# Filler transposes on the TensorEngine across its idle gaps, and separate Exp and Relu semaphores in the decoder MLP hand-off

A Trainium2 kernel in raw Bass, reviewed for correctness before it was run.

## The reference

~~~python
import numpy as np
import jax
import jax.numpy as jnp
def _softmax(x, axis=-1):
    return jax.nn.softmax(x, axis=axis)
def _gelu(x):
    return jax.nn.gelu(x, approximate=True)
def _silu(x):
    return jax.nn.silu(x)
def _sigmoid(x):
    return jax.nn.sigmoid(x)
def _layernorm(x, axis=-1, eps=1e-05):
    m = jnp.mean(x, axis=axis, keepdims=True)
    v = jnp.var(x, axis=axis, keepdims=True)
    return (x - m) / jnp.sqrt(v + eps)
def _scatter_add(tgt, idx, src, axis=0):
    return tgt.at[idx].add(src)
def _segment_sum(src, seg, n):
    return jax.ops.segment_sum(src, seg, n)
kernel_name = 'mk_adj_preln_d2_adj_r2_8a24e9'
def setup_inputs(seed: int=0):
    np.random.seed(seed)
    _w = jnp.asarray
    def _rec_inputs():
        import jax
        import jax.numpy as jnp
        _gk = jax.random.key(seed)
        x = -0.0002928 + 1 * jax.random.normal(jax.random.fold_in(_gk, 1), (2048, 256), jnp.float32)
        _w = (1.0 + jnp.arange(2048, dtype=jnp.float32)) ** (-0.5)
        _w = _w / _w.mean()
        _pij = jnp.clip(0.00195312 * _w[:, None] * _w[None, :], 0.0, 1.0)
        _a = jax.random.uniform(jax.random.fold_in(_gk, 2), (2048, 2048)) < _pij
        _a = jnp.logical_or(_a, jnp.swapaxes(_a, -1, -2))
        _a = jnp.logical_or(_a, jnp.eye(2048, dtype=bool))
        _af = _a.astype(jnp.float32)
        _af = _af * jax.random.uniform(jax.random.fold_in(_gk, 3), (2048, 2048), jnp.float32, 0.05, 5.41998)
        adj = _af
        return (x, adj)
    x, adj = _rec_inputs()
    def _L0_gnn_setup():
        import jax, jax.numpy as jnp
        import numpy as np
        N = 4096
        D = 256
        key = jax.random.key(seed)
        ks = jax.random.split(key, 6)
        s = 1.0 / np.sqrt(D)
        return {'x': jax.random.normal(ks[0], (N, D), jnp.float32), 'spatial_encoding': jax.random.normal(ks[1], (N, N), jnp.float32), 'edge_encoding': jax.random.normal(ks[2], (N, N), jnp.float32), 'Wq': jax.random.normal(ks[3], (D, D), jnp.float32) * s, 'bq': jnp.zeros((D,), jnp.float32), 'Wk': jax.random.normal(ks[4], (D, D), jnp.float32) * s, 'bk': jnp.zeros((D,), jnp.float32), 'Wv': jax.random.normal(ks[5], (D, D), jnp.float32) * s, 'bv': jnp.zeros((D,), jnp.float32)}
    _L0_gnn_all = _L0_gnn_setup()
    _L0_gnn_in = {k: v for k, v in _L0_gnn_all.items() if k in ('Wq', 'bq', 'Wk', 'bk', 'Wv', 'bv')}
    del _L0_gnn_all
    def _L1_gnn_setup():
        import jax, jax.numpy as jnp
        import numpy as np
        N, F, H = (1536, 256, 4)
        D = F // H
        ALPHA = 0.5
        EPS = 1e-06
        def _batchnorm(x, gamma, beta):
            m = jnp.mean(x, axis=0)
            v = jnp.var(x, axis=0)
            return (x - m) * jax.lax.rsqrt(v + EPS) * gamma + beta
        def _masked_softmax(scores, mask):
            s = jnp.where(mask, scores, -jnp.inf)
            att = jax.nn.softmax(s, axis=-1)
            return jnp.where(mask, att, 0.0)
        def _mlp_block(x, Wm, bm, g, b):
            h = jax.nn.elu(x @ Wm.T + bm) + x
            return _batchnorm(h, g, b)
        key = jax.random.key(seed)
        ks = jax.random.split(key, 12)
        X = jax.random.normal(ks[0], (N, F), dtype=jnp.float32)
        eye = jnp.eye(N, dtype=jnp.float32)
        local = (jax.random.uniform(ks[1], (N, N)) < 32.0 / N).astype(jnp.float32)
        local = jnp.clip(local + eye, 0.0, 1.0)
        longr = (jax.random.uniform(ks[2], (N, N)) < 16.0 / N).astype(jnp.float32)
        longr = jnp.clip(longr + eye, 0.0, 1.0)
        W = jax.random.normal(ks[3], (H, D, D), dtype=jnp.float32) * 0.1
        V = jax.random.normal(ks[4], (H, 2, D, 1), dtype=jnp.float32) * 0.1
        return {'X': X, 'local_pattern': local, 'long_range_pattern': longr, 'W': W, 'V': V, 'enc_bn_gamma': jnp.ones((F,), jnp.float32), 'enc_bn_beta': jnp.zeros((F,), jnp.float32), 'enc_mlp_W': jax.random.normal(ks[5], (F, F), dtype=jnp.float32) * 0.02, 'enc_mlp_b': jnp.zeros((F,), jnp.float32), 'enc_mlp_bn_gamma': jnp.ones((F,), jnp.float32), 'enc_mlp_bn_beta': jnp.zeros((F,), jnp.float32), 'dec_mlp_W': jax.random.normal(ks[6], (F, F), dtype=jnp.float32) * 0.02, 'dec_mlp_b': jnp.zeros((F,), jnp.float32), 'dec_mlp_bn_gamma': jnp.ones((F,), jnp.float32), 'dec_mlp_bn_beta': jnp.zeros((F,), jnp.float32)}
    _L1_gnn_all = _L1_gnn_setup()
    _L1_gnn_in = {k: v for k, v in _L1_gnn_all.items() if k in ('W', 'V', 'enc_bn_gamma', 'enc_bn_beta', 'enc_mlp_W', 'enc_mlp_b', 'enc_mlp_bn_gamma', 'enc_mlp_bn_beta', 'dec_mlp_W', 'dec_mlp_b', 'dec_mlp_bn_gamma', 'dec_mlp_bn_beta')}
    del _L1_gnn_all
    return {'x': x, 'adj': adj, 'L0_gnn_Wq': _L0_gnn_in['Wq'], 'L0_gnn_bq': _L0_gnn_in['bq'], 'L0_gnn_Wk': _L0_gnn_in['Wk'], 'L0_gnn_bk': _L0_gnn_in['bk'], 'L0_gnn_Wv': _L0_gnn_in['Wv'], 'L0_gnn_bv': _L0_gnn_in['bv'], 'L1_gnn_W': _L1_gnn_in['W'], 'L1_gnn_V': _L1_gnn_in['V'], 'L1_gnn_enc_bn_gamma': _L1_gnn_in['enc_bn_gamma'], 'L1_gnn_enc_bn_beta': _L1_gnn_in['enc_bn_beta'], 'L1_gnn_enc_mlp_W': _L1_gnn_in['enc_mlp_W'], 'L1_gnn_enc_mlp_b': _L1_gnn_in['enc_mlp_b'], 'L1_gnn_enc_mlp_bn_gamma': _L1_gnn_in['enc_mlp_bn_gamma'], 'L1_gnn_enc_mlp_bn_beta': _L1_gnn_in['enc_mlp_bn_beta'], 'L1_gnn_dec_mlp_W': _L1_gnn_in['dec_mlp_W'], 'L1_gnn_dec_mlp_b': _L1_gnn_in['dec_mlp_b'], 'L1_gnn_dec_mlp_bn_gamma': _L1_gnn_in['dec_mlp_bn_gamma'], 'L1_gnn_dec_mlp_bn_beta': _L1_gnn_in['dec_mlp_bn_beta']}
def reference(x, adj, L0_gnn_Wq, L0_gnn_bq, L0_gnn_Wk, L0_gnn_bk, L0_gnn_Wv, L0_gnn_bv, L1_gnn_W, L1_gnn_V, L1_gnn_enc_bn_gamma, L1_gnn_enc_bn_beta, L1_gnn_enc_mlp_W, L1_gnn_enc_mlp_b, L1_gnn_enc_mlp_bn_gamma, L1_gnn_enc_mlp_bn_beta, L1_gnn_dec_mlp_W, L1_gnn_dec_mlp_b, L1_gnn_dec_mlp_bn_gamma, L1_gnn_dec_mlp_bn_beta):
    import jax
    import jax.numpy as jnp
    def _L0_gnn_ref(x, spatial_encoding, edge_encoding, Wq, bq, Wk, bk, Wv, bv):
        import jax, jax.numpy as jnp
        import numpy as np
        N = 4096
        D = 256
        q = x @ Wq.T + bq
        k = x @ Wk.T + bk
        v = x @ Wv.T + bv
        scale = 1.0 / jnp.sqrt(jnp.asarray(q.shape[-1], q.dtype))
        a = q @ k.T * scale + spatial_encoding + edge_encoding
        attn = jax.nn.softmax(a, axis=-1)
        return attn @ v
    def _L1_gnn_ref(X, local_pattern, long_range_pattern, W, V, enc_bn_gamma, enc_bn_beta, enc_mlp_W, enc_mlp_b, enc_mlp_bn_gamma, enc_mlp_bn_beta, dec_mlp_W, dec_mlp_b, dec_mlp_bn_gamma, dec_mlp_bn_beta):
        import jax, jax.numpy as jnp
        import numpy as np
        N, F, H = (1536, 256, 4)
        D = F // H
        ALPHA = 0.5
        EPS = 1e-06
        def _batchnorm(x, gamma, beta):
            m = jnp.mean(x, axis=0)
            v = jnp.var(x, axis=0)
            return (x - m) * jax.lax.rsqrt(v + EPS) * gamma + beta
        def _masked_softmax(scores, mask):
            s = jnp.where(mask, scores, -jnp.inf)
            att = jax.nn.softmax(s, axis=-1)
            return jnp.where(mask, att, 0.0)
        def _mlp_block(x, Wm, bm, g, b):
            h = jax.nn.elu(x @ Wm.T + bm) + x
            return _batchnorm(h, g, b)
        n = X.shape[0]
        Xh = X.reshape(n, H, D).transpose(1, 0, 2)
        Xw = jnp.einsum('hnd,hde->hne', Xh, W)
        f1 = jnp.einsum('hnd,hd->hn', Xw, V[:, 0, :, 0])
        f2 = jnp.einsum('hnd,hd->hn', Xw, V[:, 1, :, 0])
        sig = jax.nn.sigmoid(f1[:, :, None] + f2[:, None, :])
        lmask = (local_pattern != 0)[None]
        gmask = (long_range_pattern != 0)[None]
        local_att = _masked_softmax(local_pattern[None] * sig, lmask)
        long_att = _masked_softmax(long_range_pattern[None] * sig, gmask)
        att = ALPHA * long_att + (1.0 - ALPHA) * local_att
        Xa = jnp.einsum('hij,hjd->hid', att, Xw)
        Xc = Xa.transpose(1, 0, 2).reshape(n, F)
        Xn = _batchnorm(Xc, enc_bn_gamma, enc_bn_beta)
        emb = _mlp_block(Xn, enc_mlp_W, enc_mlp_b, enc_mlp_bn_gamma, enc_mlp_bn_beta)
        Yh = emb.reshape(n, H, D).transpose(1, 0, 2)
        Y = jnp.einsum('hij,hjd->hid', att, Yh)
        Y = jnp.einsum('hnd,hed->hne', Y, W)
        Yc = Y.transpose(1, 0, 2).reshape(n, F)
        Yc = jax.nn.elu(Yc)
        out = _mlp_block(Yc, dec_mlp_W, dec_mlp_b, dec_mlp_bn_gamma, dec_mlp_bn_beta)
        return out
    h = jnp.maximum(_layernorm(x, axis=-1), 0.0)
    x = x + _L0_gnn_ref(h, adj, adj, L0_gnn_Wq, L0_gnn_bq, L0_gnn_Wk, L0_gnn_bk, L0_gnn_Wv, L0_gnn_bv)
    h = jnp.maximum(_layernorm(x, axis=-1), 0.0)
    x = x + _L1_gnn_ref(h, adj, adj, L1_gnn_W, L1_gnn_V, L1_gnn_enc_bn_gamma, L1_gnn_enc_bn_beta, L1_gnn_enc_mlp_W, L1_gnn_enc_mlp_b, L1_gnn_enc_mlp_bn_gamma, L1_gnn_enc_mlp_bn_beta, L1_gnn_dec_mlp_W, L1_gnn_dec_mlp_b, L1_gnn_dec_mlp_bn_gamma, L1_gnn_dec_mlp_bn_beta)
    return x
_drawn_inputs = setup_inputs
def setup_inputs(seed=0):
    import zlib
    import numpy as np
    out = dict(_drawn_inputs(seed))
    spreads = {'L0_gnn_bq': (0.0, 0.644),
     'L0_gnn_bk': (0.0, 0.8),
     'L0_gnn_bv': (0.0, 0.1),
     'L1_gnn_enc_bn_gamma': (1.0, 0.2),
     'L1_gnn_enc_bn_beta': (0.0, 0.8),
     'L1_gnn_enc_mlp_b': (0.0, 0.8),
     'L1_gnn_enc_mlp_bn_gamma': (1.0, 0.2),
     'L1_gnn_enc_mlp_bn_beta': (0.0, 0.55),
     'L1_gnn_dec_mlp_b': (0.0, 0.8),
     'L1_gnn_dec_mlp_bn_gamma': (1.0, 0.2),
     'L1_gnn_dec_mlp_bn_beta': (0.0, 0.1)}
    factors = {}
    for name, (base, spread) in spreads.items():
        noise = np.random.default_rng([zlib.crc32(name.encode()), seed]).standard_normal(out[name].shape)
        drawn = base * np.exp(spread * noise) if base else spread * noise
        out[name] = jnp.asarray(drawn.astype(out[name].dtype))
    for name, factor in factors.items():
        out[name] = (out[name] * factor).astype(out[name].dtype)
    return out
~~~

## The kernel before

This version passed the check below.

Parts that the change does not touch are left out, as marked.

~~~python
from contextlib import ExitStack
import concourse.bass as bass
from concourse import mybir
ALU = mybir.AluOpType
ACT = mybir.ActivationFunctionType
AX_X = mybir.AxisListType.X
F32 = mybir.dt.float32
F32R = mybir.dt.float32r
P = 128
KIB = 1024
BIG = 1.0e36
ROW_FLOOR = -1.0e27
ABOVE_ONE = 1.0 + 2.0 ** -23
LN_EPS = 1e-5
BN_EPS = 1e-6
BQ, BK, ENC_G, ENC_B, EMLP_B, EMLP_G, EMLP_BETA, DMLP_B, DMLP_G, DMLP_BETA = range(10)
def build(nc, x, adj, wqT, wkT, wvT, bv, cols, w_head, w_headT, v_head, enc_wT, dec_wT, out):
    N, D = x.shape
    H, E, _ = w_head.shape
    T = N // P
    KC = D // P
    CH = 512
    NCH = N // CH
    TPC = CH // P
    assert E * H == D and KC == 2 and H == 4 and T == 16
    adjm_dram = nc.dram_tensor("adjm_dram", [N, N], F32)
    att_dram = nc.dram_tensor("att_dram", [T * H, P, N], F32)
    with ExitStack() as ctx:
        def small(name, shape, dt=F32):
            return ctx.enter_context(nc.sbuf_tensor(name, shape, dt))
        def sem(name):
            return ctx.enter_context(nc.semaphore(name))
        ident = small("ident", [P, P])
        vec = small("vec", [P, 10, KC])
        bq_s = small("bq_s", [P, KC])
        neg_half = small("neg_half", [P, T])
# ... lines 37 to 69 left out
        h2T = scratch[:, 2].rearrange("p (c n) -> p c n", c=KC)
        yt, yc, e1, e2, r2 = [scratch[:, n].rearrange("p (c n) -> p c n", c=KC) for n in range(5)]
        base = 16 * KIB
        def at(name, shape, kib, dt=F32):
# ... lines 74 to 102 left out
        bank0 = ctx.enter_context(nc.psum_tensor("bank0", [P, CH], F32))
        banks123 = ctx.enter_context(nc.psum_tensor("banks123", [P, 3, CH], F32))
        banks4567 = ctx.enter_context(nc.psum_tensor("banks4567", [P, 4, CH], F32))
# ... lines 106 to 165 left out
        eT_filled = sem("eT_filled")
        attA = sem("attA")
        attB = sem("attB")
        pair_done = sem("pair_done")
        att_out = [sem(f"att_out{h}") for h in range(H)]
        hval_ready = sem("hval_ready")
        hrec_ready = sem("hrec_ready")
        hinv_ready = sem("hinv_ready")
        rbT_filled = sem("rbT_filled")
        rb_ready = sem("rb_ready")
        xc_ready = sem("xc_ready")
        xc_stats = sem("xc_stats")
        bn_mv = sem("bn_mv")
        bn_ve = sem("bn_ve")
        bn_rs = sem("bn_rs")
        bn_a = sem("bn_a")
        bn_t = sem("bn_t")
        bn_b = sem("bn_b")
        xn0_ready = sem("xn0_ready")
        xn1_ready = sem("xn1_ready")
        z_done = sem("z_done")
        z_exp = sem("z_exp")
        z_relu = sem("z_relu")
        z_t = sem("z_t")
        hb_ready = sem("hb_ready")
        hb_stats = sem("hb_stats")
        embT_filled = sem("embT_filled")
        emb_act = sem("emb_act")
        ring_in = [[sem(f"ring_in{b}{c}") for c in range(KC)] for b in range(4)]
        y_done = sem("y_done")
        yb_ready = sem("yb_ready")
        ys_ready = sem("ys_ready")
        yt_ready = sem("yt_ready")
        yw_done = sem("yw_done")
        e1_ready = sem("e1_ready")
        t1_ready = sem("t1_ready")
        yc_ready = sem("yc_ready")
        zd_done = sem("zd_done")
        zd_exp = sem("zd_exp")
        t2_ready = sem("t2_ready")
        hd_ready = sem("hd_ready")
        hd_stats = sem("hd_stats")
        hdn0_ready = sem("hdn0_ready")
        hdn1_ready = sem("hdn1_ready")
        oT_filled = sem("oT_filled")
        o_ready = sem("o_ready")
        out_stored = sem("out_stored")
        waits_apart = [sem(f"waits_apart{n}") for n in range(2)]
        block = ctx.enter_context(nc.Block())
        def wait(eng, s, value):
            if not isinstance(value, int) or value > 0:
                eng.wait_ge(s, value)
        def wait_apart(eng, s, value):
            if isinstance(value, int):
                wait(eng, s, value)
            else:
                eng.wait_ge(s, value).then_inc(waits_apart[eng is nc.vector], 1)
        def tile_no(i, count=T):
            if isinstance(i, int):
                return i
            return nc.s_assert_within(i, 0, count - 1, skip_runtime_bounds_check_because="the loop's count is fixed")
        def tile_cols(i):
            return bass.ds(tile_no(i) * P, P)
        def tile_row(i):
            return bass.ds(tile_no(i), 1)
        def loads(i, b):
            return 8 * i + (8 if b else 16)
        F2_PARTS = [(h, g) for g in range(NCH) for h in range(H)]
        F2_ACT = [n for n in range(H * NCH) if n < 6 or n % 2 == 0]
        F2_DVE = [n for n in range(H * NCH) if n not in F2_ACT]
        F2_EARLY = H * (NCH - 1)
        PROJ = [(which, f) for which in range(2) for f in range(KC)] + [(2, t) for t in range(TPC)]
        NP = len(PROJ)
        PROJ_BANKS = (0, 1, 2, 3, 6, 7)
        N_WEIGHT_DMAS = 3 + 1 + 1
        @block.sync
        def _(sp):
            for g in range(NCH):
                sp.dma_start(x_sb[:, TPC * g:TPC * (g + 1)],
                             x[g * CH:(g + 1) * CH, :].rearrange("(t p) d -> p t d", p=P)).then_inc(x_in[g], 16)
                if g == 0:
                    for n, w in enumerate((wqT, wkT, wvT)):
                        sp.dma_start(wqkv[:, n], w.rearrange("(c p) d -> p c d", p=P)).then_inc(weights_in, 16)
                    sp.dma_start(vec[:], cols).then_inc(weights_in, 16)
                    sp.dma_start(bvb[:], bv.partition_broadcast(P)).then_inc(weights_in, 16)
            for k in range(2):
# ... lines 252 to 324 left out
        def _(pool):
# ... lines 326 to 328 left out
            pool.memset(neg_half[:], -0.5).then_inc(const_ready, 1)
            pool.memset(ident[:], 0.0).then_inc(const_ready, 1)
            pool.wait_ge(const_ready, 2)
            pool.affine_select(out=ident[:], in_=ident[:], compare_op=ALU.not_equal, fill=1.0,
                               base=0, pattern=[[-1, P]], channel_multiplier=1).then_inc(const_ready, 1)
            for g in range(NCH):
# ... lines 335 to 338 left out
            for g in range(NCH):
                gs = slice(TPC * g, TPC * (g + 1))
                pool.wait_ge(hn_all_ready, TPC * (g + 1))
                pool.tensor_tensor(x_sb[:, gs], x_sb[:, gs], bvb[:].unsqueeze(1).broadcast_to([P, TPC, D]),
                                   ALU.add).then_inc(bv_added, 1)
            def copy_q(k, b):
                pool.tensor_copy(qcur[:, b], qhl[:, :, tile_cols(k)]).then_inc(qcur_ready, 1)
# ... lines 346 to 369 left out
            def sigmoid(i, h):
                wait_apart(pool, tanh_ready, H * i + h + 1)
                pool.tensor_scalar(eb[:, h], eb[:, h], ABOVE_ONE, 0.5, ALU.add, ALU.mult).then_inc(sig_ready, 1)
            def negate_max(i, b, h):
                wait_apart(pool, hmax_ready, H * i + h + 1)
# ... lines 375 to 396 left out
        def _(act):
            act.wait_ge(weights_in, 16 * N_WEIGHT_DMAS)
            act.activation(bq_s[:], vec[:, BQ], ACT.Copy, scale=1.0 / 32).then_inc(bq_ready, 1)
            for which in range(3):
                act.activation(whl[:, which, 0:KC], wqkv[:, which], ACT.Copy,
                               scale=1.0 / 32 if which == 0 else 1.0).then_inc(w_headed, 1)
            def relu_head(g):
                for c in range(KC):
                    act.wait_ge(hT_filled, KC * g + c + 1)
                    wait(act, proj_done, NP * (g - 1))
                    act.activation(hT[:, g % 2, c], bank[4 + c][:], ACT.Relu).then_inc(hT_headed, 1)
            def proj_head(m):
                g, (which, f) = m // NP, PROJ[m % NP]
                src = bank[PROJ_BANKS[m % 6]]
                act.wait_ge(proj_done, m + 1)
                if which < 2:
                    act.activation((qhl, khl)[which][:, f, g * CH:(g + 1) * CH], src, ACT.Identity,
                                   bias=(bq_s, vec[:, BK])[which][:, f:f + 1]).then_inc(proj_headed, 1)
                else:
                    act.activation(vhl[:, TPC * g + f, 0:D], src[:, 0:D], ACT.Copy).then_inc(proj_headed, 1)
# ... lines 417 to 422 left out
            def probs(k, b):
                act.wait_ge(negm_ready, k + 1)
                act.activation(sc[:, b], sc[:, b], ACT.Exp, bias=negm[:, b:b + 1],
                               accum_out=rsum[:, b:b + 1]).then_inc(probs_ready, 1)
            def head(k, g):
# ... lines 428 to 431 left out
            def relu_hnT(k):
                act.wait_ge(hnT_filled, k + 1)
                act.activation(h2T, bank[7][:, 0:D].rearrange("p (c n) -> p c n", c=KC), ACT.Relu
                               ).then_inc(h2T_ready, 1)
            def copy_xw(k):
# ... lines 437 to 471 left out
            def tanh(i, b, h):
                if h == 0:
                    act.wait_ge(fcur_ready, i + 1)
                wait(act, eT_filled, 2 * (H * (i - 1) + h + 1))
                act.activation(eb[:, h], f2b[:, h], ACT.Tanh, bias=fcur[:, b, h:h + 1], scale=0.5
                               ).then_inc(tanh_ready, 1)
            def exp(i, b, h):
                act.wait_ge(hneg_ready, H * i + h + 1)
                act.activation(eb[:, h], eb[:, h], ACT.Exp, bias=hneg[:, b, h:h + 1],
                               accum_out=hsum[:, b, h:h + 1]).then_inc(exp_ready, 1)
            def copy_eT(i, h):
# ... lines 483 to 499 left out
                act.wait_ge(f2_dve, len([n for n in F2_DVE if n <= F2_EARLY + h]))
                if h < 2:
                    tanh(0, 0, h)
            tile_d(0, 0, first=True)
            tile_d(1, 1)
            tile_d(2, 0)
            with act.Fori(3, T - 1, 2) as i:
                tile_d(i, 1)
                tile_d(i + 1, 0)
            tile_d(T - 1, 1, last=True)
            copy_eT(T - 1, H - 1)
            act.wait_ge(bn_b, 1)
            for c in range(NCH):
                act.activation(xc[:, 1, c * CH:(c + 1) * CH], xc[:, 1, c * CH:(c + 1) * CH], ACT.Identity,
                               bias=bnb[:, 1:2], scale=bna[:, 1:2]).then_inc(xn1_ready, 1)
            def copy_emb(n):
                act.wait_ge(embT_filled, n + 1)
                act.activation(emb[:, 2 * n:2 * n + 2], bank[4 + n % 4].rearrange("p (t d) -> p t d", t=2),
                               ACT.Copy).then_inc(emb_act, 1)
            for n in range(KC * NCH):
                f = n % KC
                act.wait_ge(z_done, n + 1)
                wait(act, hb_ready, n - 1)
                act.activation(et[:, n % 2], bank[n % 4][:], ACT.Exp, bias=vec[:, EMLP_B, f:f + 1]
                               ).then_inc(z_exp, 1)
                act.activation(et[:, 2 + n % 2], bank[n % 4][:], ACT.Relu, bias=vec[:, EMLP_B, f:f + 1]
                               ).then_inc(z_relu, 1)
                if n >= 4:
                    copy_emb(n - 4)
            for n in range(4, T // 2):
                copy_emb(n)
            def elu_in(n):
                act.wait_ge(yw_done, n + 1)
                act.activation(e1, bank[2][:, 0:D].rearrange("p (c n) -> p c n", c=KC), ACT.Exp
                               ).then_inc(e1_ready, 1)
            def mlp_out(n):
                act.wait_ge(zd_done, n + 1)
                for f in range(KC):
                    act.activation(e2[:, f], bank[3][:, f * P:(f + 1) * P], ACT.Exp,
                                   bias=vec[:, DMLP_B, f:f + 1])
                    last = act.activation(r2[:, f], bank[3][:, f * P:(f + 1) * P], ACT.Relu,
                                          bias=vec[:, DMLP_B, f:f + 1])
                last.then_inc(zd_exp, 1)
            def step_f(n):
                wait(act, yc_ready, n - 1)
                elu_in(n - 1)
                wait(act, hd_ready, n - 1)
                mlp_out(n - 1)
            step_f(1)
            with act.Fori(2, T + 1) as n:
                step_f(n)
            act.wait_ge(bn_b, 3)
            for c in range(NCH):
                act.activation(hd[:, 1, c * CH:(c + 1) * CH], hd[:, 1, c * CH:(c + 1) * CH], ACT.Identity,
                               bias=bnb[:, 1:2], scale=bna[:, 1:2]).then_inc(hdn1_ready, 1)
        @block.tensor
        def _(pe):
            PRODUCTS = ((0, 0), (0, 1), (1, 0))
            def transpose_h(g):
                for c in range(KC):
                    wait(pe, hT_split, KC * (g - 1) + c + 1)
                    pe.wait_ge(hn_all_ready, TPC * (g + 1))
                    for t in range(TPC):
                        last = pe.transpose(bank[4 + c][:, t * P:(t + 1) * P],
                                            hn_all[:, TPC * g + t, c * P:(c + 1) * P], ident[:])
                    last.then_inc(hT_filled, 1)
            pe.wait_ge(const_ready, 3)
            transpose_h(0)
            pe.wait_ge(w_split, 3)
            for m in range(NP * NCH):
                g, (which, f) = m // NP, PROJ[m % NP]
                dst = bank[PROJ_BANKS[m % 6]]
                if m % NP == 0:
                    pe.wait_ge(hT_split, KC * (g + 1))
                wait(pe, proj_split, m - 5)
                for n, (a, z) in enumerate(PRODUCTS):
                    for c in range(KC):
                        if which < 2:
                            w, h = whl[:, which, KC * a + c, f * P:(f + 1) * P], hT[:, g % 2, KC * z + c]
                            last = pe.matmul(dst, w, h, start=(n == c == 0), stop=(n == 2 and c == KC - 1))
                        else:
                            h, w = hT[:, g % 2, KC * a + c, f * P:(f + 1) * P], whl[:, 2, KC * z + c]
                            last = pe.matmul(dst[:, 0:D], h, w, start=(n == c == 0), stop=(n == 2 and c == KC - 1))
                last.then_inc(proj_done, 1)
                if m % NP == 2 * KC - 1 and g + 1 < NCH:
                    transpose_h(g + 1)
            pe.wait_ge(heads_in, 16 * 3 * H)
            pe.wait_ge(proj_split, NP * NCH)
            for c in range(KC):
                last = pe.matmul(bank[7][:, 4 * c:4 * c + 4], wTbd[:, c], vbd[:, c])
            last.then_inc(wv_done, 1)
            def scores(k, b, chunks):
                pe.wait_ge(qcur_ready, k + 1)
                for n in chunks:
                    wait(pe, scores_used, NCH * (k - 1) + n + 1)
                    for c in range(KC):
                        for a, z in ((0, 0), (0, KC), (KC, 0)):
                            last = pe.matmul(bank[n][:], qcur[:, b, a + c], khl[:, z + c, n * CH:(n + 1) * CH],
                                             start=(c == 0 and a == z), stop=(c == KC - 1 and a > 0))
                    last.then_inc(scores_ready, 1)
            def transpose_probs(k, b, g):
                if g == 0:
                    pe.wait_ge(probs_ready, k + 1)
                wait(pe, probsT_rest, NCH * k + g - 1)
                for t in range(TPC):
                    last = pe.transpose(bank[4 + g % 2][:, t * P:(t + 1) * P],
                                        sc[:, b, g * CH + t * P:g * CH + (t + 1) * P], ident[:])
                last.then_inc(probsT_filled, 1)
            def attend(k, g):
# ... lines 609 to 624 left out
            def transpose_hn(k):
                pe.wait_ge(hn_ready, k + 1)
                wait(pe, xw_copied, 2 * k)
                for c in range(KC):
                    last = pe.transpose(bank[7][:, c * P:(c + 1) * P], hn[:, c * P:(c + 1) * P], ident[:])
                last.then_inc(hnT_filled, 1)
            def project_w(k):
# ... lines 632 to 665 left out
            def spread_f2(n):
# ... lines 667 to 672 left out
                for t in range(TPC):
                    last = pe.transpose(bank[n % 4][:, t * P:(t + 1) * P],
                                        fnat[:, TPC * g + t, 2 * h + 1:2 * h + 2].broadcast_to([P, P]), ident[:])
                last.then_inc(f2_filled, 1)
            pe.wait_ge(scores_used, NCH * T)
# ... lines 678 to 689 left out
            def transpose_e(i, h):
                pe.wait_ge(exp_ready, H * i + h + 1)
                u = H * i + h
                for n in range(NCH):
# ... lines 694 to 697 left out
                    for t in range(TPC):
                        j = TPC * n + t
                        last = pe.transpose(bank[n][:, t * P:(t + 1) * P], eb[:, h, j * P:(j + 1) * P], ident[:])
                    if n in (0, NCH - 1):
                        last.then_inc(eT_filled, 1)
# ... lines 703 to 710 left out
                        h = 2 * c + m
                        last = pe.matmul(bank[4 + KC * b + c][m * E:(m + 1) * E, 0:P],
                                         xw[:, j, h * E:(h + 1) * E], att[:, h, j * P:(j + 1) * P],
                                         start=(j == 0), stop=(j == T - 1))
                if half:
                    last.then_inc(pair_done, 1)
            def spread_rinv(i, b):
                pe.wait_ge(hinv_ready, i + 1)
                for c in range(KC):
                    pe.transpose(bank[4 + KC * b + c][:, P:2 * P],
                                 hinv[:, 2 * c:2 * c + 2].rearrange("p h e -> p (h e)"), ident[:]
                                 ).then_inc(rbT_filled, 1)
            def tile_d(i, b, first=False):
                if not first:
                    transpose_e(i - 1, 3)
                    attend_pair(i - 1, 1 - b, 0, 1)
                transpose_e(i, 0)
                if not first:
                    attend_pair(i - 1, 1 - b, 1, 0)
                transpose_e(i, 1)
                if not first:
                    attend_pair(i - 1, 1 - b, 1, 1)
                    spread_rinv(i - 1, 1 - b)
                transpose_e(i, 2)
                attend_pair(i, b, 0, 0)
            pe.wait_ge(f2_act, len(F2_ACT))
            pe.wait_ge(f2_dve, len(F2_DVE))
            tile_d(0, 0, first=True)
            tile_d(1, 1)
            tile_d(2, 0)
            with pe.Fori(3, T - 1, 2) as i:
                tile_d(i, 1)
                tile_d(i + 1, 0)
            tile_d(T - 1, 1)
            transpose_e(T - 1, 3)
            attend_pair(T - 1, 1, 0, 1)
            attend_pair(T - 1, 1, 1, 0)
            attend_pair(T - 1, 1, 1, 1)
            spread_rinv(T - 1, 1)
            pe.wait_ge(wmlp_in, 32)
            def mlp_enc(n):
                c, f = n // KC, n % KC
                pe.wait_ge(xn0_ready, c + 1)
                pe.wait_ge(xn1_ready, c + 1)
                wait(pe, z_relu, n - 3)
                for a in range(KC):
                    last = pe.matmul(bank[n % 4][:], wmlp[:, 0, a, f * P:(f + 1) * P],
                                     xc[:, a, c * CH:(c + 1) * CH], start=(a == 0), stop=(a == KC - 1))
                last.then_inc(z_done, 1)
            def transpose_emb(n):
                pe.wait_ge(hb_ready, KC * (2 * n // TPC + 1))
                wait(pe, emb_act, n - 3)
                for t in range(2):
                    for a in range(KC):
                        j = 2 * n + t
                        last = pe.transpose(bank[4 + n % 4][:, t * D + a * P:t * D + (a + 1) * P],
                                            hb[:, a, j * P:(j + 1) * P], ident[:])
                last.then_inc(embT_filled, 1)
            for n in range(KC * NCH):
                mlp_enc(n)
                if n >= 4:
                    transpose_emb(n - 4)
            for n in range(4, T // 2):
                transpose_emb(n)
            def attend_emb(n, src, c):
                wait(pe, yt_ready, KC * (n - 1) + c + 1)
                for j in range(T):
                    for m in range(2):
                        h = 2 * c + m
                        last = pe.matmul(bank[c][m * E:(m + 1) * E, 0:P], emb[:, j, h * E:(h + 1) * E],
                                         src[:, m, j * P:(j + 1) * P], start=(j == 0), stop=(j == T - 1))
                last.then_inc(y_done, 1)
            def times_w(n):
                pe.wait_ge(yt_ready, KC * (n + 1))
                wait(pe, yc_ready, n)
                for c in range(KC):
                    last = pe.matmul(bank[2][:, c * P:(c + 1) * P], wTbd[:, c], yt[:, c])
                last.then_inc(yw_done, 1)
            def mlp(n):
                pe.wait_ge(yc_ready, n + 1)
                wait(pe, zd_exp, n)
                for f in range(KC):
                    for a in range(KC):
                        last = pe.matmul(bank[3][:, f * P:(f + 1) * P], wmlp[:, 1, a, f * P:(f + 1) * P],
                                         yc[:, a], start=(a == 0), stop=(a == KC - 1))
                last.then_inc(zd_done, 1)
            pe.wait_ge(emb_act, T // 2)
            attend_emb(0, att[:, 0:2], 0)
            attend_emb(0, att[:, 2:4], 1)
            def step(n, b, loads):
                pe.wait_ge(ring_in[b][0], 16 * loads)
                attend_emb(n, ring[b][0], 0)
                times_w(n - 1)
                pe.wait_ge(ring_in[b][1], 16 * loads)
                attend_emb(n, ring[b][1], 1)
                mlp(n - 1)
            for b in range(1, 4):
                step(b, b, 1)
            with pe.Fori(1, T // 4) as r:
                for b in range(4):
                    step(4 * r + b, b, r + (1 if b else 0))
            times_w(T - 1)
            mlp(T - 1)
            for n in range(T // 2):
                c = 2 * n // TPC
                pe.wait_ge(hdn0_ready, c + 1)
                pe.wait_ge(hdn1_ready, c + 1)
                wait(pe, o_ready, n - 3)
                for t in range(2):
                    for a in range(KC):
                        j = 2 * n + t
                        last = pe.transpose(bank[4 + n % 4][:, t * D + a * P:t * D + (a + 1) * P],
                                            hd[:, a, j * P:(j + 1) * P], ident[:])
                last.then_inc(oT_filled, 1)
        @block.vector
        def _(dve):
            def row_stats(g):
                gs = slice(TPC * g, TPC * (g + 1))
                dve.wait_ge(x_in[g], 16)
                for t in range(TPC * g, TPC * (g + 1)):
                    dve.bn_stats(bnst[:, 0, t], x_sb[:, t]).then_inc(ln1_stats, 1)
                for t in range(TPC * g, TPC * (g + 1)):
                    dve.wait_ge(ln1_stats, t + 1)
                    dve.bn_aggr(mv1[:, t], bnst[:, 0, t]).then_inc(ln1_mv, 1)
                dve.wait_ge(ln1_mv, TPC * (g + 1))
                dve.tensor_scalar(veps[:, gs], mv1[:, gs, 1], LN_EPS, None, ALU.add).then_inc(ln1_veps, 1)
            def normalise_rows(g):
                dve.wait_ge(ln1_rstd, g + 1)
                for t in range(TPC * g, TPC * (g + 1)):
                    dve.tensor_scalar(hn_all[:, t], x_sb[:, t], mv1[:, t, 0:1], rstd1[:, t:t + 1],
                                      ALU.subtract, ALU.mult).then_inc(hn_all_ready, 1)
            def relu_rest(g):
                for c in range(KC):
                    dve.wait_ge(hT_headed, KC * g + c + 1)
                    dve.scalar_tensor_tensor(hT[:, g % 2, KC + c], bank[4 + c][:], 0.0,
                                             hT[:, g % 2, c].bitcast(F32), ALU.max, ALU.subtract
                                             ).then_inc(hT_split, 1)
            def proj_rest(m):
                g, (which, f) = m // NP, PROJ[m % NP]
                src = bank[PROJ_BANKS[m % 6]]
                dve.wait_ge(proj_headed, m + 1)
                if which < 2:
                    dst, cs = (qhl, khl)[which], slice(g * CH, (g + 1) * CH)
                    dve.scalar_tensor_tensor(dst[:, KC + f, cs], src, (bq_s, vec[:, BK])[which][:, f:f + 1],
                                             dst[:, f, cs].bitcast(F32), ALU.add, ALU.subtract
                                             ).then_inc(proj_split, 1)
                else:
# ... lines 858 to 885 left out
            def score_rows(k, b, n):
# ... lines 887 to 890 left out
                cs = slice(n * CH, (n + 1) * CH)
                dve.tensor_tensor_reduce(sc[:, b, cs], bank[n][:], adjt[:, b, cs], 2.0, -3.0e38, ALU.add,
                                         ALU.max, cmax[:, b, n:n + 1]).then_inc(scores_used, 1)
            def row_max(k, b):
# ... lines 895 to 909 left out
            def mask_add(k, b):
                dve.wait_ge(mask_ready, k + 1)
                dve.tensor_tensor(msk[:, b], msk[:, b], adjt[:, b], ALU.add).then_inc(masked, 1)
            def residual(k, b):
                row = x_sb[:, tile_row(k)].rearrange("p o d -> p (o d)")
                dve.wait_ge(pv_group, NCH * (k + 1))
                dve.reciprocal(rinv[:], rsum[:, b:b + 1]).then_inc(rinv_ready, 1)
                dve.wait_ge(rinv_ready, k + 1)
                dve.scalar_tensor_tensor(xt, bank[6][:, 0:D], rinv[:], row, ALU.mult, ALU.add
                                         ).then_inc(xt_ready, 1)
                dve.wait_ge(xt_ready, k + 1)
                dve.scalar_tensor_tensor(row, bank[6][:, D:2 * D], rinv[:], xt, ALU.mult, ALU.add
                                         ).then_inc(x1_ready, 1)
                wait_apart(dve, x1_ready, k + 1)
# ... lines 924 to 926 left out
                dve.wait_ge(ln2_mv, k + 1)
                dve.tensor_scalar(veps2[:], mv2[:, 1:2], LN_EPS, None, ALU.add).then_inc(ln2_veps, 1)
            def normalise(k):
                dve.wait_ge(ln2_rstd, k + 1)
# ... lines 931 to 966 left out
            for n in F2_DVE:
                h, g = F2_PARTS[n]
                dve.wait_ge(f2_filled, n + 1)
                dve.tensor_copy(f2b[:, h, g * CH:(g + 1) * CH], bank[n % 4]).then_inc(f2_dve, 1)
            def bias(i, b):
                wait(dve, tanh_ready, H * (i - 1))
                f1 = fnat[:, tile_row(i)].rearrange("p o (h k) -> p (o h) k", k=2)[:, :, 0]
# ... lines 974 to 1005 left out
            def tile_d(i, b, first=False, last=False):
                for h in range(H):
                    ahead = (i, b, h + 1) if h + 1 < H else (i + 1, 1 - b, 0)
                    more = h + 1 < H or not last
                    if h == 0 and not last:
                        bias(i + 1, 1 - b)
                    if more:
                        head_max(*ahead)
# ... lines 1014 to 1023 left out
            dve.wait_ge(xw_copied, 2 * T)
            bias(0, 0)
            head_max(0, 0, 0)
            tile_d(0, 0, first=True)
# ... lines 1028 to 1038 left out
            def bn_affine(n, parts, gamma, beta):
# ... lines 1040 to 1042 left out
                dve.wait_ge(bn_mv, KC * (n + 1))
                dve.tensor_scalar(bnve[:], bnmv[:, :, 1], BN_EPS, None, ALU.add).then_inc(bn_ve, 1)
                dve.wait_ge(bn_rs, n + 1)
                dve.tensor_tensor(bna[:], vec[:, gamma], bnrs[:], ALU.mult).then_inc(bn_a, 1)
                dve.wait_ge(bn_a, n + 1)
                dve.tensor_tensor(bnt[:], bnmv[:, :, 0], bna[:], ALU.mult).then_inc(bn_t, 1)
                dve.wait_ge(bn_t, n + 1)
                dve.tensor_tensor(bnb[:], vec[:, beta], bnt[:], ALU.subtract).then_inc(bn_b, 1)
                dve.wait_ge(bn_b, n + 1)
            def affine0(buf, done):
                for c in range(NCH):
                    cs = slice(c * CH, (c + 1) * CH)
                    dve.tensor_scalar(buf[:, 0, cs], buf[:, 0, cs], bna[:, 0:1], bnb[:, 0:1], ALU.mult,
                                      ALU.add).then_inc(done, 1)
            dve.wait_ge(xc_stats, KC * T)
            bn_affine(0, T, ENC_G, ENC_B)
# ... lines 1059 to 1062 left out
                dve.bn_stats(bnst[:, f, c], hb[:, f, c * CH:(c + 1) * CH]).then_inc(hb_stats, 1)
            for n in range(KC * NCH):
                f, c = n % KC, n // KC
                cs = slice(c * CH, (c + 1) * CH)
                dve.wait_ge(z_exp, n + 1)
                if f == 0:
                    dve.wait_ge(xn0_ready, c + 1)
                else:
                    dve.wait_ge(xn1_ready, c + 1)
                dve.scalar_tensor_tensor(et[:, 4 + n % 2], et[:, n % 2], 1.0, xc[:, f, cs], ALU.min, ALU.add
                                         ).then_inc(z_t, 1)
                if n > 0:
                    stats_hb(n - 1)
                dve.wait_ge(z_relu, n + 1)
                dve.wait_ge(z_t, n + 1)
                dve.scalar_tensor_tensor(hb[:, f, cs], et[:, 2 + n % 2], -1.0, et[:, 4 + n % 2], ALU.add,
                                         ALU.add).then_inc(hb_ready, 1)
            stats_hb(KC * NCH - 1)
            dve.wait_ge(hb_stats, KC * NCH)
            bn_affine(1, NCH, EMLP_G, EMLP_BETA)
            def scale_y(n, tile, c):
                wait(dve, yt_ready, KC * (n - 1) + c + 1)
                dve.tensor_scalar(yb[:, c], rb[:, c, tile_cols(tile)], 0.0, bnb[:, c:c + 1], ALU.is_gt, ALU.mult
                                  ).then_inc(yb_ready, 1)
                dve.wait_ge(y_done, KC * n + c + 1)
                wait(dve, yw_done, n)
                dve.tensor_tensor(yt[:, c], bank[c][:, 0:P], rb[:, c, tile_cols(tile)], ALU.mult
                                  ).then_inc(ys_ready, 1)
                dve.wait_ge(yb_ready, KC * n + c + 1)
                dve.wait_ge(ys_ready, KC * n + c + 1)
                dve.scalar_tensor_tensor(yt[:, c], yt[:, c], bna[:, c:c + 1], yb[:, c], ALU.mult, ALU.add
                                         ).then_inc(yt_ready, 1)
            def elu(n):
                dve.wait_ge(e1_ready, n + 1)
                dve.tensor_scalar(e1, e1, 1.0, -1.0, ALU.min, ALU.add).then_inc(t1_ready, 1)
                wait(dve, zd_done, n)
                dve.wait_ge(t1_ready, n + 1)
                dve.scalar_tensor_tensor(yc, bank[2][:, 0:D].rearrange("p (c n) -> p c n", c=KC), 0.0,
                                         e1, ALU.max, ALU.add).then_inc(yc_ready, 1)
            def mlp_out(n, tile):
                dve.wait_ge(zd_exp, n + 1)
                dve.scalar_tensor_tensor(e2, e2, 1.0, yc, ALU.min, ALU.add).then_inc(t2_ready, 1)
                dve.wait_ge(t2_ready, n + 1)
                dve.scalar_tensor_tensor(hd[:, :, tile_cols(tile)], r2, -1.0, e2, ALU.add, ALU.add
                                         ).then_inc(hd_ready, 1)
                dve.wait_ge(hd_ready, n + 1)
                for c in range(KC):
                    dve.bn_stats(bnst[:, c, tile_row(tile)].rearrange("p o s -> p (o s)"),
                                 hd[:, c, tile_cols(tile)]).then_inc(hd_stats, 1)
            scale_y(0, T - 1, 0)
            scale_y(0, T - 1, 1)
            def step_f(n, tile, before):
                scale_y(n, tile, 0)
                elu(n - 1)
                scale_y(n, tile, 1)
                mlp_out(n - 1, before)
            step_f(1, 0, T - 1)
            step_f(2, 1, 0)
            step_f(3, 2, 1)
            with dve.Fori(1, T // 4) as r:
                for b in range(4):
                    step_f(4 * r + b, 4 * r + b - 1, 4 * r + b - 2)
            elu(T - 1)
            mlp_out(T - 1, T - 2)
            dve.wait_ge(hd_stats, KC * T)
            bn_affine(2, T, DMLP_G, DMLP_BETA)
            affine0(hd, hdn0_ready)
            for n in range(T // 2):
                dve.wait_ge(oT_filled, n + 1)
                dve.tensor_tensor(ob[:, 2 * n:2 * n + 2], bank[4 + n % 4][:].rearrange("p (t d) -> p t d", t=2),
                                  x_sb[:, 2 * n:2 * n + 2], ALU.add).then_inc(o_ready, 1)
def kernel(**inputs):
    import numpy as np
    import concourse.bacc as bacc
    from concourse.bass_utils import run_bass_kernel_spmd
    a = {k: np.asarray(v) for k, v in inputs.items()}
    names = ["L0_gnn_bq", "L0_gnn_bk", "L1_gnn_enc_bn_gamma", "L1_gnn_enc_bn_beta", "L1_gnn_enc_mlp_b",
             "L1_gnn_enc_mlp_bn_gamma", "L1_gnn_enc_mlp_bn_beta", "L1_gnn_dec_mlp_b",
             "L1_gnn_dec_mlp_bn_gamma", "L1_gnn_dec_mlp_bn_beta"]
    arrays = {
        "x": a["x"],
        "adj": a["adj"],
        "wqT": a["L0_gnn_Wq"].T,
        "wkT": a["L0_gnn_Wk"].T,
        "wvT": a["L0_gnn_Wv"].T,
        "bv": a["L0_gnn_bv"],
        "cols": np.stack([a[n] for n in names]).reshape(len(names), -1, P).transpose(2, 0, 1),
        "w_head": a["L1_gnn_W"],
        "w_headT": a["L1_gnn_W"].transpose(0, 2, 1),
        "v_head": a["L1_gnn_V"][..., 0].transpose(0, 2, 1),
        "enc_wT": a["L1_gnn_enc_mlp_W"].T,
        "dec_wT": a["L1_gnn_dec_mlp_W"].T,
    }
    arrays = {f"in_{k}": np.ascontiguousarray(v) for k, v in arrays.items()}
    nc = bacc.Bacc("TRN2", target_bir_lowering=False, num_devices=1, dynamic_dma_scratch_size=KIB)
    args = [nc.dram_tensor(k, v.shape, mybir.dt.from_np(v.dtype), kind="ExternalInput").ap()
            for k, v in arrays.items()]
    out = nc.dram_tensor("out", a["x"].shape, mybir.dt.from_np(a["x"].dtype), kind="ExternalOutput").ap()
    build(nc, *args, out)
    r = run_bass_kernel_spmd(nc, [arrays], core_ids=[0])
    return r.results[0]["out"]
~~~

## The change

The change aims to keep the TensorEngine's clock from dropping while it waits on other engines. A helper, `keep_warm`, issues dummy identity transposes into PSUM bank 7 before and after the first `transpose_h`, after the last attention tile, and before the output transposes. In the decoder MLP, ScalarE now issues both Exps before both Relus and signals them on `zd_exp` and `zd_relu`. VectorE can then start its `min`/`add` step, now in `mlp_in`, while the Relus still run.

~~~diff
--- before.py
+++ after.py
@@ -201,8 +201,9 @@
         t1_ready = sem("t1_ready")
         yc_ready = sem("yc_ready")
         zd_done = sem("zd_done")
         zd_exp = sem("zd_exp")
+        zd_relu = sem("zd_relu")
         t2_ready = sem("t2_ready")
         hd_ready = sem("hd_ready")
         hd_stats = sem("hd_stats")
         hdn0_ready = sem("hdn0_ready")
@@ -535,12 +536,12 @@
             def mlp_out(n):
                 act.wait_ge(zd_done, n + 1)
                 for f in range(KC):
                     act.activation(e2[:, f], bank[3][:, f * P:(f + 1) * P], ACT.Exp,
-                                   bias=vec[:, DMLP_B, f:f + 1])
-                    last = act.activation(r2[:, f], bank[3][:, f * P:(f + 1) * P], ACT.Relu,
-                                          bias=vec[:, DMLP_B, f:f + 1])
-                last.then_inc(zd_exp, 1)
+                                   bias=vec[:, DMLP_B, f:f + 1]).then_inc(zd_exp, 1)
+                for f in range(KC):
+                    act.activation(r2[:, f], bank[3][:, f * P:(f + 1) * P], ACT.Relu,
+                                   bias=vec[:, DMLP_B, f:f + 1]).then_inc(zd_relu, 1)
             def step_f(n):
                 wait(act, yc_ready, n - 1)
                 elu_in(n - 1)
                 wait(act, hd_ready, n - 1)
@@ -553,8 +554,11 @@
                 act.activation(hd[:, 1, c * CH:(c + 1) * CH], hd[:, 1, c * CH:(c + 1) * CH], ACT.Identity,
                                bias=bnb[:, 1:2], scale=bna[:, 1:2]).then_inc(hdn1_ready, 1)
         @block.tensor
         def _(pe):
+            def keep_warm(count):
+                for _ in range(count):
+                    pe.transpose(bank[7][:, 0:P], ident[:], ident[:])
             PRODUCTS = ((0, 0), (0, 1), (1, 0))
             def transpose_h(g):
                 for c in range(KC):
                     wait(pe, hT_split, KC * (g - 1) + c + 1)
@@ -563,9 +567,11 @@
                         last = pe.transpose(bank[4 + c][:, t * P:(t + 1) * P],
                                             hn_all[:, TPC * g + t, c * P:(c + 1) * P], ident[:])
                     last.then_inc(hT_filled, 1)
             pe.wait_ge(const_ready, 3)
+            keep_warm(18)
             transpose_h(0)
+            keep_warm(8)
             pe.wait_ge(w_split, 3)
             for m in range(NP * NCH):
                 g, (which, f) = m // NP, PROJ[m % NP]
                 dst = bank[PROJ_BANKS[m % 6]]
@@ -746,8 +752,9 @@
             attend_pair(T - 1, 1, 0, 1)
             attend_pair(T - 1, 1, 1, 0)
             attend_pair(T - 1, 1, 1, 1)
             spread_rinv(T - 1, 1)
+            keep_warm(40)
             pe.wait_ge(wmlp_in, 32)
             def mlp_enc(n):
                 c, f = n // KC, n % KC
                 pe.wait_ge(xn0_ready, c + 1)
@@ -787,9 +794,9 @@
                     last = pe.matmul(bank[2][:, c * P:(c + 1) * P], wTbd[:, c], yt[:, c])
                 last.then_inc(yw_done, 1)
             def mlp(n):
                 pe.wait_ge(yc_ready, n + 1)
-                wait(pe, zd_exp, n)
+                wait(pe, zd_relu, KC * n)
                 for f in range(KC):
                     for a in range(KC):
                         last = pe.matmul(bank[3][:, f * P:(f + 1) * P], wmlp[:, 1, a, f * P:(f + 1) * P],
                                          yc[:, a], start=(a == 0), stop=(a == KC - 1))
@@ -810,8 +817,9 @@
                 for b in range(4):
                     step(4 * r + b, b, r + (1 if b else 0))
             times_w(T - 1)
             mlp(T - 1)
+            keep_warm(48)
             for n in range(T // 2):
                 c = 2 * n // TPC
                 pe.wait_ge(hdn0_ready, c + 1)
                 pe.wait_ge(hdn1_ready, c + 1)
@@ -1098,11 +1106,13 @@
                 wait(dve, zd_done, n)
                 dve.wait_ge(t1_ready, n + 1)
                 dve.scalar_tensor_tensor(yc, bank[2][:, 0:D].rearrange("p (c n) -> p c n", c=KC), 0.0,
                                          e1, ALU.max, ALU.add).then_inc(yc_ready, 1)
+            def mlp_in(n):
+                dve.wait_ge(zd_exp, KC * (n + 1))
+                dve.scalar_tensor_tensor(e2, e2, 1.0, yc, ALU.min, ALU.add).then_inc(t2_ready, 1)
             def mlp_out(n, tile):
-                dve.wait_ge(zd_exp, n + 1)
-                dve.scalar_tensor_tensor(e2, e2, 1.0, yc, ALU.min, ALU.add).then_inc(t2_ready, 1)
+                dve.wait_ge(zd_relu, KC * (n + 1))
                 dve.wait_ge(t2_ready, n + 1)
                 dve.scalar_tensor_tensor(hd[:, :, tile_cols(tile)], r2, -1.0, e2, ALU.add, ALU.add
                                          ).then_inc(hd_ready, 1)
                 dve.wait_ge(hd_ready, n + 1)
@@ -1114,16 +1124,18 @@
             def step_f(n, tile, before):
                 scale_y(n, tile, 0)
                 elu(n - 1)
                 scale_y(n, tile, 1)
+                mlp_in(n - 1)
                 mlp_out(n - 1, before)
             step_f(1, 0, T - 1)
             step_f(2, 1, 0)
             step_f(3, 2, 1)
             with dve.Fori(1, T // 4) as r:
                 for b in range(4):
                     step_f(4 * r + b, 4 * r + b - 1, 4 * r + b - 2)
             elu(T - 1)
+            mlp_in(T - 1)
             mlp_out(T - 1, T - 2)
             dve.wait_ge(hd_stats, KC * T)
             bn_affine(2, T, DMLP_G, DMLP_BETA)
             affine0(hd, hdn0_ready)
~~~

## The check

The check is the build for the chip, then a run in the instruction-level simulator with its race detector on. The run must end, and the outputs must be finite and agree with the reference within bounds. The ways it can end:

A. it passes
B. a data race: two accesses to the same memory (SBUF, PSUM or DRAM) that nothing orders, a PSUM bank conflict among them
C. a semaphore race: a wait that different increments can meet, or an increment or clear that is not ordered with a wait and can change what the wait sees
D. deadlock or hang: instructions wait on each other for ever, whether the build finds the cycle, the simulator stops, or the run times out
E. NaN or inf turns up in an output or on the way
F. wrong values: finite, but they differ from the reference by more than the check allows
G. a read of memory that was never written or still holds another tile's data, or an access out of bounds
H. the build refuses the kernel: no space, an operand or instruction that the hardware rules do not allow, or a check of the builder such as low-precision accumulation
I. the chip stops the program with an error

## The review, before the run

**keep_warm and bank 7.** The helper issues `pe.transpose(bank[7][:, 0:P], ident[:], ident[:])` with no wait of its own. Each call site is therefore safe only if TensorE's earlier waits already prove that bank 7 holds nothing still to be read.

- `keep_warm(18)` and `keep_warm(8)`: these follow `pe.wait_ge(const_ready, 3)`, so `ident` is complete. No engine has read bank 7 yet. Its next use is projection m=5 (`PROJ_BANKS[5]` is 7), a later TensorE write with `start=True`. Safe.
- `keep_warm(48)`: the last readers of bank 7 are the `copy_emb` activations. TensorE passed `pe.wait_ge(emb_act, T // 2)` before `attend_emb(0, ...)`. The decoder loop uses only banks 0 to 3. The next bank 7 write is the output transpose n=3, on the same engine. Safe.
- `keep_warm(40)`: this follows `attend_pair(T - 1, 1, 1, 1)` and `spread_rinv(T - 1, 1)`. With b=1 and c=1 the attention destination is `bank[4 + KC * b + c][m * E:(m + 1) * E, 0:P]`, where 4 + 2 + 1 = 7. Heads 2 and 3 of the last row tile therefore sit in `bank[7][:, 0:P]`, exactly the helper's target. `spread_rinv` has just put the reciprocals in columns P:2P of the same bank.

The consumer of that tile must read both column ranges to form `rb` and `xc`. It cannot have the reciprocals before `rbT_filled`, which the transposes directly in front of the fillers signal.

TensorE's last wait is `pe.wait_ge(hinv_ready, i + 1)`, which is about the input of `spread_rinv` and not about the evacuation. No wait on `xc_ready`, `rb_ready` or `xc_stats` stands between. The next waits, `wmlp_in` and `xn0_ready`, come after the 40 writes.

Before the change, those later waits protected banks 4 to 7, because `transpose_emb` first waits on `hb_ready`. The fillers run ahead of that protection. They can replace the last tile's attention with an identity matrix while it is being read.

Even the read of columns P:2P overlaps a TensorE write in the same bank and quadrants. The PSUM page of the Trainium skill (PSUM — Partial Sum Buffer) calls that a collision whatever the columns. This place deserves the least trust. The evacuation code is in left-out lines, but no placement of it gives TensorE a wait it does not have.

**zd_exp and zd_relu counts.** ScalarE adds KC=2 to each per tile. VectorE waits for `KC * (n + 1)` on `zd_exp` before reading `e2`, and for the same count on `zd_relu` before reading `r2`. TensorE's `wait(pe, zd_relu, KC * n)` before refilling bank 3 needs both Relus of tile n-1. The Exps precede them on in-order ScalarE, the same reliance the old single increment had. Counts match in the peeled steps, the loop and the tail, where `mlp_in(T - 1)` is added. Safe.

**e2, r2 and yc reuse.** ScalarE waits `hd_ready` at n-1 before overwriting `e2` and `r2`, and both VectorE readers of tile n-2 come before that increment. `mlp_in(n-1)` runs before the next `elu` overwrites `yc`, as before. Safe.

**Deadlock.** ScalarE's Exps and Relus still depend only on `zd_done`, `hd_ready` and earlier work. No new cycle appears.

**Build limits.** One semaphore is added. Back-to-back waits on loop values already occur in `scale_y`. The transposes are 128×128 fp32 into fp32 PSUM, the same form as existing ones. Safe.

**Numerics.** The decoder arithmetic is unchanged. If the bank 7 overlap went unreported, the last tile's `xc` columns would be finite and wrong, and batch norm would spread the error.

Chances: A 4%, B 90%, C 1%, D 1%, E 0.5%, F 2%, G 0.5%, H 0.5%, I 0.5%.

Forecast: B

## The result

The version failed with a data race.

~~~text
PsumBankConflict: PSUM bank conflict (core 0): DVE READ(banks4567) and the earlier PE WRITE(banks4567) both use PSUM bank 7, partitions 0-31, and nothing orders them: the earlier instruction is PE instruction #3632 and engine DVE is only synchronized with PE instructions through #3612. Two engines may not access one 2048-byte PSUM bank within the same 32-partition quadrant at the same time, reads included and whether or not their bytes overlap (here partitions 0-127 on PE and 0-127 on DVE): the bank is one single-ported RAM per partition and the hardware does not arbitrate. On trn2 the NEFF runs to completion and NRT reports TRAINIUM_NC_ERROR_TYPE_PSUM_COLLISION (NRT_EXEC_COMPLETED_WITH_ERR, code 1004), a colliding read can return corrupted data and a colliding Activation or DVE write is mostly dropped; measured for every pairing of a PE write, an Activation read or write and a DVE read or write in one block, clean across quadrants and across banks. Order the two with a semaphore wait, or put them on different banks. (neuron-cc's scheduler fences such pairs, in a pass concourse does not run; Tile serializes the accesses to each PSUM bank.)
Prior Instruction I-3232 :  PE Matmult out=[dt.float32@banks4567_set+1536:[[2048, 128], [1, 128]]] in=[dt.float32@ident_set:[[128, 128], [1, 128]], dt.float32@ident_set:[[128, 128], [1, 128]]] start_tensor_calc=True stop_tensor_calc=True is_transpose=True tile_size=(128, 128) tile_position=(0, 0) 
Current Instruction I-5015 : DVE TensorCopy wait:S[rbT_filled]>=32 out=[dt.float32@rb_78_set+1920:[[4096, 128], [2048, 2], [1, 128]]] in=[dt.float32@banks4567_set+1152:[[2048, 128], [512, 2], [1, 128]]]  update:S[rb_ready]++1
~~~

## The repair

A later version passed the same check. Against the failing version:

~~~diff
--- before.py
+++ after.py
@@ -549,34 +549,34 @@
             step_f(1)
             with act.Fori(2, T + 1) as n:
                 step_f(n)
             act.wait_ge(bn_b, 3)
             for c in range(NCH):
                 act.activation(hd[:, 1, c * CH:(c + 1) * CH], hd[:, 1, c * CH:(c + 1) * CH], ACT.Identity,
                                bias=bnb[:, 1:2], scale=bna[:, 1:2]).then_inc(hdn1_ready, 1)
         @block.tensor
         def _(pe):
-            def keep_warm(count):
+            def keep_warm(count, free):
                 for _ in range(count):
-                    pe.transpose(bank[7][:, 0:P], ident[:], ident[:])
+                    pe.transpose(free[:, 0:P], ident[:], ident[:])
             PRODUCTS = ((0, 0), (0, 1), (1, 0))
             def transpose_h(g):
                 for c in range(KC):
                     wait(pe, hT_split, KC * (g - 1) + c + 1)
                     pe.wait_ge(hn_all_ready, TPC * (g + 1))
                     for t in range(TPC):
                         last = pe.transpose(bank[4 + c][:, t * P:(t + 1) * P],
                                             hn_all[:, TPC * g + t, c * P:(c + 1) * P], ident[:])
                     last.then_inc(hT_filled, 1)
             pe.wait_ge(const_ready, 3)
-            keep_warm(18)
+            keep_warm(18, bank[7])
             transpose_h(0)
-            keep_warm(8)
+            keep_warm(8, bank[7])
             pe.wait_ge(w_split, 3)
             for m in range(NP * NCH):
                 g, (which, f) = m // NP, PROJ[m % NP]
                 dst = bank[PROJ_BANKS[m % 6]]
                 if m % NP == 0:
                     pe.wait_ge(hT_split, KC * (g + 1))
                 wait(pe, proj_split, m - 5)
                 for n, (a, z) in enumerate(PRODUCTS):
                     for c in range(KC):
@@ -747,19 +747,19 @@
             with pe.Fori(3, T - 1, 2) as i:
                 tile_d(i, 1)
                 tile_d(i + 1, 0)
             tile_d(T - 1, 1)
             transpose_e(T - 1, 3)
             attend_pair(T - 1, 1, 0, 1)
             attend_pair(T - 1, 1, 1, 0)
             attend_pair(T - 1, 1, 1, 1)
             spread_rinv(T - 1, 1)
-            keep_warm(40)
+            keep_warm(40, bank[0])
             pe.wait_ge(wmlp_in, 32)
             def mlp_enc(n):
                 c, f = n // KC, n % KC
                 pe.wait_ge(xn0_ready, c + 1)
                 pe.wait_ge(xn1_ready, c + 1)
                 wait(pe, z_relu, n - 3)
                 for a in range(KC):
                     last = pe.matmul(bank[n % 4][:], wmlp[:, 0, a, f * P:(f + 1) * P],
                                      xc[:, a, c * CH:(c + 1) * CH], start=(a == 0), stop=(a == KC - 1))
@@ -812,19 +812,19 @@
                 attend_emb(n, ring[b][1], 1)
                 mlp(n - 1)
             for b in range(1, 4):
                 step(b, b, 1)
             with pe.Fori(1, T // 4) as r:
                 for b in range(4):
                     step(4 * r + b, b, r + (1 if b else 0))
             times_w(T - 1)
             mlp(T - 1)
-            keep_warm(48)
+            keep_warm(48, bank[7])
             for n in range(T // 2):
                 c = 2 * n // TPC
                 pe.wait_ge(hdn0_ready, c + 1)
                 pe.wait_ge(hdn1_ready, c + 1)
                 wait(pe, o_ready, n - 3)
                 for t in range(2):
                     for a in range(KC):
                         j = 2 * n + t
                         last = pe.transpose(bank[4 + n % 4][:, t * D + a * P:t * D + (a + 1) * P],
~~~

## Why

The fault is `keep_warm(40)`, placed directly after `spread_rinv(T - 1, 1)`, with a helper that always writes `bank[7][:, 0:P]`.

For the last row tile, i = T - 1 = 15 and b = 1. Both `attend_pair` and `spread_rinv` address `bank[4 + KC * b + c]`. That is bank 6 for c = 0 and bank 7 for c = 1. The attention result sits in columns 0:P and the spread reciprocals in columns P:2P. When the fillers are issued, bank 7 is a result buffer that no wait has shown to be read, not a free one.

In TensorE's code the order is:

1. `attend_pair(T - 1, 1, 1, 1)` writes bank 7.
2. `spread_rinv(T - 1, 1)` passes `pe.wait_ge(hinv_ready, i + 1)`, then issues two transposes, each incrementing `rbT_filled`.
3. Forty fillers write bank 7. Nothing stands between step 2 and step 3.
4. `pe.wait_ge(wmlp_in, 32)` follows, then the waits of `mlp_enc`.

VectorE's read is a TensorCopy that waits for `rbT_filled` to reach 32, which is 16 tiles times KC = 2. The second transpose of the last `spread_rinv` gives that count.

- The copy's output offset is 1920 = 15 × 128, which is the last row tile.
- Its input offset is 1152 = 2 × 512 + 128, with two blocks 512 apart. That is columns 128 to 255 of banks 6 and 7.
- The TensorE write is at 1536 = 3 × 512, which is columns 0 to 127 of bank 7, from `ident` and `ident`. Of the four `keep_warm` calls, only the 40-count one fits a race with this copy.

The semaphore tells VectorE that TensorE has finished through instruction #3612. The filler #3632 lies beyond that, and TensorE waits for no VectorE progress before issuing it. If #3612 is the second spread transpose and a filler is one instruction, #3632 is the twentieth of the forty. The columns are disjoint, but the rule is per bank and quadrant, so the checker reports a bank conflict.

The earlier version passed because the next TensorE writes after `spread_rinv` go to banks 0 to 3. Banks 4 to 7 are next written in `transpose_emb`, behind `hb_ready`. The fillers ran ahead of that ordering.

The repair gives `keep_warm` a `free` argument and passes `bank[0]` at this one site. That line removes the fault: the fillers no longer share a bank with the reciprocal copy. Bank 0 was last filled by `transpose_e(T - 1, 3)`. The later `attend_pair` calls for head 3 read `att`, which must have been copied out of banks 0 to 3, so TensorE should already be ordered behind those reads. The waits that enforce this are in left-out lines. The repaired version passed the race check, which supports it.

This is a cure, not a silencing: the write no longer touches live data. The new parameter is only the means. The other three calls still pass `bank[7]`, and the `zd_exp`/`zd_relu` split is unchanged. Both pass in the repaired version, so neither was at fault.

The evidence does not settle whether a filler also destroyed attention values in columns 0:P before VectorE read them. The reported pair is the reciprocal copy, and the reader of columns 0:P is in left-out code.

## On a chip

Yes, when the two overlap in time, which nothing prevents: the PSUM page of the Trainium skill and the tool message both say that a TensorE write and a VectorE read in one bank and quadrant at the same time raise a collision, the run completing with status 1004, and that colliding reads can return wrong data. By the code, the fillers also write over columns 0:P, where the last tile's attention for heads 2 and 3 was placed; whether that data had already been read is not shown.

## The review in hindsight

The forecast was right. The deciding step was to substitute b = 1 and c = 1 into the attention destination, "4 + 2 + 1 = 7", and then to look for a TensorE wait between `spread_rinv` and the fillers and find none. It also explained why the earlier code was safe: the next write to banks 4 to 7 stood behind `hb_ready`.

The review put first the overwrite of the attention in columns 0:P. The tool stopped on the case it put second: "Even the read of columns P:2P overlaps a TensorE write in the same bank and quadrants." The printed run does not confirm the overwrite. Its verdicts on the other three `keep_warm` sites and on the `zd_exp`/`zd_relu` counts stand, since the repaired version keeps them and passes.

## What to carry to other kernels

A dummy instruction that writes PSUM is a real writer: at every call site, find the last reader of its bank and the wait by which the writing engine knows that reader has finished. Evaluate computed bank indices for the last peeled trip, because one bank may be free at one call site and full at another. A wait that protected a bank from the next real write does not protect it from filler inserted ahead of that wait. Unused columns do not help, since the conflict is per bank and 32-partition quadrant.
